# A change to a kernel

A Trainium2 kernel in Tile for eight cores. Each change is traced through the code before it is run; then its result is given, and at the end why.

## The inputs

From the reference program:

~~~python
kernel_name = 'mk_perceiver_d1_seqx_r2_4ba89f'
~~~

The reference program's inputs, by name, type and shape, before any split over the cores:

~~~text
x: bfloat16 [2, 512, 512]
ctx_1024: bfloat16 [2, 8192, 512]
L0_attn_Wq: bfloat16 [512, 512]
L0_attn_Wkv: bfloat16 [512, 128]
L0_attn_Wo: bfloat16 [512, 512]
L0_attn_norm_w: bfloat16 [512]
L0_attn_norm_b: bfloat16 [512]
L0_attn_out_norm_w: bfloat16 [512]
L0_attn_out_norm_b: bfloat16 [512]
L0_ffn_router_w: bfloat16 [8, 512]
L0_ffn_w_gate: bfloat16 [8, 1024, 512]
L0_ffn_w_up: bfloat16 [8, 1024, 512]
L0_ffn_w_down: bfloat16 [8, 512, 1024]
~~~

## The kernel

This version passes the check below.

~~~python
import concourse.bass as bass
from concourse import mybir
F32 = mybir.dt.float32
F16 = mybir.dt.float16
BF16 = mybir.dt.bfloat16
U32 = mybir.dt.uint32
ACT = mybir.ActivationFunctionType
ALU = mybir.AluOpType
AX = mybir.AxisListType
GROUPS = [list(range(8))]
EPS = 1e-5
NF = 8
def input_shard_spec():
    al = ("core_a", "core_b", "hbm")
    return {
        "ctx_1024": (None, al, None),
        "L0_ffn_w_gate": (None, al, None),
        "L0_ffn_w_up": (None, al, None),
        "L0_ffn_w_down": (None, None, al),
    }
def kernel(tc, ins, outs):
    nc = tc.nc
    x, ctx = ins["x"], ins["ctx_1024"]
    out = outs[0]
    pe, dve, act, pool = nc.tensor, nc.vector, nc.scalar, nc.gpsimd
    with (
        tc.sbuf_pool(name="cst", bufs=1) as cst,
        tc.sbuf_pool(name="wk", bufs=2) as wk,
        tc.sbuf_pool(name="sm", bufs=2) as sm,
        tc.psum_pool(name="ps", bufs=1) as ps,
    ):
        def G():
            return ps.tile([128, 512], F32, name="g", bufs=3)
        def PO():
            return ps.tile([128, 512], F32, name="po", bufs=2)
        def RT(shape=(128, 512), dt=F32):
            return ps.tile(list(shape), dt, name="r", bufs=2)
        def MT(shape=(128, 512), dt=F32):
            return ps.tile(list(shape), dt, name="m", bufs=1)
        xn = [cst.tile([128, 4, 512], BF16, name=f"xn{b}") for b in range(2)]
        cn = [[cst.tile([128, 4, 512], BF16, name=f"cn{b}{c}") for c in range(2)] for b in range(2)]
        ctxT = [[cst.tile([128, 4, 512], BF16, name=f"ctxT{c}" if b == 0 else f"ctxT1{c}") for c in range(2)] for b in range(2)]
        for k in range(4):
            nc.sync.dma_start(out=xn[0][:, k, :], in_=x[0, k * 128:(k + 1) * 128, :])
        def load_ctxT(b, c):
            nc.sync.dma_start_transpose(out=ctxT[b][c][:], in_=ctx[b, c * 512:(c + 1) * 512, :])
        def load_cn(b, c):
            nc.sync.dma_start(out=cn[b][c][:],
                              in_=ctx[b, c * 512:(c + 1) * 512, :].rearrange("(k p) d -> p k d", p=128))
        for c in range(2):
            load_ctxT(0, c)
            load_cn(0, c)
        load_ctxT(1, 0)
        load_ctxT(1, 1)
        warm = cst.tile([128, 512], BF16, name="warm")
        dve.memset(warm[:], 0.0)
        idb = cst.tile([128, 128], BF16, name="idb")
        idf = cst.tile([128, 128], F32, name="idf")
        for t in (idb, idf):
            pool.memset(t[:], 1.0)
            pool.affine_select(out=t[:], in_=t[:], compare_op=ALU.is_equal, fill=0.0, base=0,
                               pattern=[[-1, 128]], channel_multiplier=1)
        mhalf = cst.tile([128, 4], F32, name="mhalf")
        pool.memset(mhalf[:], -0.5)
        idh = cst.tile([128, 128], F16, name="idh")
        pool.tensor_copy(out=idh[:], in_=idf[:])
        onesf = cst.tile([128, 128], F32, name="onesf")
        pool.memset(onesf[:], 1.0)
        onesh = cst.tile([64, 128], F16, name="onesh")
        pool.memset(onesh[:], 1.0)
        nw = cst.tile([128, 4], F32, name="nw")
        nb = cst.tile([128, 4], F32, name="nb")
        rwT = cst.tile([128, 4, 8], F32, name="rwT")
        csr = cst.tile([128, 8], F32, name="csr")
        def warmup(n):
            t = G()
            for i in range(n):
                pe.matmul(t[:], warm[:, 0:128], warm[:], start=True, stop=True)
        def stats(src, eps1, mul, n):
            st = sm.tile([64, 6], F32, name="st" + n)
            dve.bn_stats(out=st[:], in_=src)
            mv = sm.tile([64, 2], F32, name="mv" + n)
            dve.bn_aggr(out=mv[:], in_=st[:])
            r = sm.tile([64, 1], F32, name="r" + n)
            dve.tensor_scalar(out=r[:], in0=mv[:, 1:2], scalar1=mul, scalar2=eps1, op0=ALU.mult, op1=ALU.add)
            pool.tensor_tensor(out=r[:], in0=r[:], in1=mhalf[0:64, 0:1], op=ALU.pow)
            return mv, r
        recv = [cst.tile([128, 4, 512], F32, name=f"recv{b}") for b in range(2)]
        kva = [cst.tile([68, 4, 8, 16], F16, name=f"kva{b}") for b in range(2)]
        vv = [cst.tile([128, 4, 64], F16, name=f"vv{b}") for b in range(2)]
        hsa = [cst.tile([128, 8, 4, 64], BF16, name=f"hsa{b}") for b in range(2)]
        wba = [recv[b][:].rearrange("p a f -> p (a f)").bitcast(F16)
               .rearrange("p (r e t) -> p r e t", r=8, e=8) for b in range(2)]
        yr = [[cst.tile([128, 8, 2, 64], BF16, name=f"yr{b}{i}") for i in range(2)] for b in range(2)]
        fa = [[hsa[b][64 * i:64 * i + 64].rearrange("p r k t -> p r (k t)") for i in range(2)] for b in range(2)]
        ones_col = cst.tile([128, 1], F16, name="ones_col")
        pool.memset(ones_col[:], 1.0)
        for b in range(2):
            pool.memset(kva[b][64:68], 1.0)
        shared = [t[:] for t in recv + vv + hsa + yr[0] + yr[1]] + [t[0:64] for t in kva]
        xT = [cst.tile([128, 4, 512], BF16, name="xT", bufs=2) for b in range(2)]
        rbm = [cst.tile([128, 2, 512], F32, name=f"rbm{b}") for b in range(2)]
        def prep(b):
            for k in range(4):
                tp = (G if b == 0 else PO)() if False else ps.tile([128, 4, 128], BF16, name="r" if k % 2 else "po", bufs=2)
                for j in range(4):
                    pe.transpose(tp[:, j, :], xn[b][:, k, j * 128:(j + 1) * 128], idb[:])
                if b == 0 or k % 2 == 0:
                    act.copy(out=xT[b][:, :, k * 128:(k + 1) * 128], in_=tp[:])
                else:
                    dve.tensor_copy(out=xT[b][:, :, k * 128:(k + 1) * 128], in_=tp[:])
            mv4 = cst.tile([128, 4, 2], F32, name=f"mv4{b}")
            for k in range(4):
                st = sm.tile([128, 6], F32, name=f"sta{k}", bufs=2)
                dve.bn_stats(out=st[:], in_=xn[b][:, k, :])
                dve.bn_aggr(out=mv4[:, k, :], in_=st[:])
            rm = cst.tile([128, 4, 2], F32, name=f"rm{b}")
            dve.tensor_scalar(out=rm[:, :, 0], in0=mv4[:, :, 1], scalar1=EPS, scalar2=None, op0=ALU.add)
            pool.tensor_tensor(out=rm[:, :, 0], in0=rm[:, :, 0], in1=mhalf[:], op=ALU.pow)
            dve.tensor_tensor(out=rm[:, :, 1], in0=mv4[:, :, 0], in1=rm[:, :, 0], op=ALU.mult)
            for s in range(2):
                dg = wk.tile([128, 4, 128], F32, name="dg", bufs=1)
                (dve if b == 0 else pool).tensor_tensor(
                    out=dg[:], in0=idf[:].unsqueeze(1).broadcast_to((128, 4, 128)),
                    in1=rm[:, :, s].unsqueeze(2).broadcast_to((128, 4, 128)), op=ALU.mult)
                pb = ps.tile([128, 512], F32, name="r", bufs=2)
                pe.matmul(pb[:], onesf[:], dg[:].rearrange("p a b -> p (a b)"), start=True, stop=True)
                (act.copy if s else dve.tensor_copy)(out=rbm[b][:, s, :], in_=pb[:])
        def small_transposes():
            tp = MT((128, 2, 4), BF16)
            for i, nme in enumerate(("norm_w", "norm_b")):
                pe.transpose(tp[:, i, :], rows[nme][:], idb[:4, :4])
            dve.tensor_copy(out=nw[:], in_=tp[:, 0, :])
            dve.tensor_copy(out=nb[:], in_=tp[:, 1, :])
            tp = MT((128, 4, 8), BF16)
            for k in range(4):
                pe.transpose(tp[:, k, :], rw[:, k * 128:(k + 1) * 128], idb[:8, :8])
            dve.tensor_copy(out=rwT[:], in_=tp[:])
            pc = MT((128, 8))
            for k in range(4):
                pe.matmul(pc[:], onesf[:], rwT[:, k, :], start=(k == 0), stop=(k == 3))
            dve.tensor_copy(out=csr[:], in_=pc[:])
        def weight_transposes():
            n_ = 0
            for n in ("gate", "up", "down"):
                for e in range(8):
                    tp = ps.tile([128, 4, 128], BF16, name="g", bufs=3)
                    src = wnat[n, e // 4]
                    for j in range(4):
                        pe.transpose(tp[:, j, :], src[:, e % 4, j * 128:(j + 1) * 128], idb[:])
                    if n == "down":
                        o = wdT[e // 4][:, e % 4, :].rearrange("p (j f) -> p j f", j=4)
                    else:
                        o = (wgT if n == "gate" else wuT)[:, :, e * 128:(e + 1) * 128]
                    act.copy(out=o, in_=tp[:]) if n_ % 2 else dve.tensor_copy(out=o, in_=tp[:])
                    n_ += 1
        def gemms(cc, b, sems):
            hT = cst.tile([128, NF, 512], F16, name="hT", bufs=2)
            cs = cst.tile([128, NF], F32, name=f"cs{b}")
            po = {}
            def gemm2(k, f):
                if f == 0:
                    po[k] = PO()
                pe.matmul(po[k][:], hT[:, f, k * 128:(k + 1) * 128], cn[b][f // 4][:, f % 4, :], start=(f == 0), stop=(f == NF - 1))
            def send(k):
                pt = wk.tile([128, 512], F32, name=f"pt{k}", bufs=1)
                dve.scalar_tensor_tensor(out=pt[:], in0=xn[b][:, k, :], scalar=0.125, in1=po[k][:], op0=ALU.mult, op1=ALU.add)
                inc = cc.remote_dma_broadcast_einops(
                    recv[b][:, k, :], pt[:], remote_sem=sems[k], rearrange="R (S p) f -> S (R p) f")
                cc.wait_inc(sems[k], inc, acquire=[recv[b][:, k, :]])
            LAG = 3
            for f in range(NF):
                pg = G()
                for k in range(4):
                    pe.matmul(pg[:], ctxT[b][f // 4][:, k, (f % 4) * 128:(f % 4 + 1) * 128], xT[b][:, k, :],
                              start=(k == 0), stop=(k == 3))
                scr = wk.tile([128, 512], BF16, name="scr", bufs=2)
                act.activation(out=scr[:], in_=cn[b][f // 4][:, f % 4, :], func=ACT.Copy, scale=-1.0, accum_out=cs[:, f:f + 1])
                u = wk.tile([128, 512], F32, name="u", bufs=4)
                dve.tensor_tensor(out=u[:], in0=pg[:], in1=rbm[b][:, 0, :], op=ALU.mult)
                xx = wk.tile([128, 512], F16, name="xx", bufs=4)
                dve.scalar_tensor_tensor(out=xx[:], in0=rbm[b][:, 1, :], scalar=cs[:, f:f + 1], in1=u[:], op0=ALU.mult, op1=ALU.add)
                g = wk.tile([128, 512], F16, name="g", bufs=4)
                act.activation(out=g[:], in_=xx[:], func=ACT.Gelu_apprx_tanh)
                pool.tensor_tensor(out=hT[:, f, :], in0=g[:], in1=xx[:], op=ALU.mult)
                if f >= LAG:
                    for k in range(2):
                        gemm2(k, f - LAG)
            for k in range(2):
                for f in range(NF - LAG, NF):
                    gemm2(k, f)
                send(k)
            for k in range(2, 4):
                for f in range(NF):
                    gemm2(k, f)
                send(k)
        x2 = [cst.tile([64, 512], F32, name=f"x2{b}") for b in range(2)]
        def attention(cc, b, sems):
            nmd = cst.tile([128, 4, 4], F16, name=f"nmd{b}")
            pool.memset(nmd[:], 0.0)
            x1p = MT((64, 512))
            for k in range(4):
                pe.matmul(x1p[:], sel[:, k].rearrange("p a c -> p (a c)"), recv[b][:, k, :], start=(k == 0), stop=(k == 3))
            mv, r = stats(x1p[:], EPS * EPS, 1.0 + EPS, f"b{b}")
            z0 = wk.tile([64, 512], F16, name="z0", bufs=1)
            dve.tensor_scalar(out=z0[:], in0=x1p[:], scalar1=mv[:, 0:1], scalar2=r[:], op0=ALU.subtract, op1=ALU.mult)
            x1 = wk.tile([64, 512], F32, name="x1", bufs=1)
            act.copy(out=x1[:], in_=x1p[:])
            xb = wk.tile([64, 512], F32, name="xb", bufs=1)
            pool.tensor_tensor(out=xb[:], in0=x1[:], in1=onb[:], op=ALU.add)
            zT = wk.tile([128, 4, 64], F16, name="zT", bufs=1)
            tz = RT((128, 4, 64), F16)
            for k in range(4):
                pe.transpose(tz[:, k, :], z0[:, k * 128:(k + 1) * 128], idh[0:64, 0:64])
            for k in range(4):
                if k % 2 == 0:
                    dve.tensor_scalar(out=zT[:, k, :], in0=tz[:, k, :], scalar1=nw[:, k:k + 1], scalar2=nb[:, k:k + 1],
                                      op0=ALU.mult, op1=ALU.add)
                else:
                    act.activation(out=zT[:, k, :], in_=tz[:, k, :], func=ACT.Identity, scale=nw[:, k:k + 1],
                                   bias=nb[:, k:k + 1])
            pk = MT((64, 2, 64))
            for k in range(4):
                pe.matmul(pk[:, 0, :], wkv[:, k, 0:64], zT[:, k, :], start=(k == 0), stop=(k == 3))
            for k in range(4):
                pe.matmul(pk[:, 1, :], zT[:, k, :], wkv[:, k, 64:128], start=(k == 0), stop=(k == 3))
            kk = wk.tile([64, 64], F16, name="kk", bufs=1)
            act.copy(out=kk[:], in_=pk[:, 0, :])
            vk = wk.tile([64, 64], F16, name="vk", bufs=1)
            dve.tensor_copy(out=vk[:], in_=pk[:, 1, :])
            i0 = cc.remote_dma_broadcast_einops(kva[b][0:64], kk[:].rearrange("p (j t) -> p j t", j=4), remote_sem=sems[0], repeat="R p j t -> S p j R t")
            cc.wait_inc(sems[0], i0, acquire=[kva[b][0:64]])
            i1 = cc.remote_dma_broadcast_einops(vv[b][:], vk[:].rearrange_multi_partition("(j p) f -> j p f", j=4), remote_sem=sems[1],
                                                repeat="R j p f -> S (R p) j f")
            cc.wait_inc(sems[1], i1, acquire=[vv[b][:]])
            qTa = cst.tile([68, 8, 64], F16, name=f"qTa{b}")
            pq = RT((128, 4, 64))
            for c in range(4):
                for k in range(4):
                    pe.matmul(pq[:, c, :], wq[:, k, c * 128:(c + 1) * 128], zT[:, k, :], start=(k == 0), stop=(k == 3))
            dve.tensor_scalar(out=qTa[0:64, 0::2, :], in0=pq[0:64], scalar1=0.125, scalar2=None, op0=ALU.mult)
            act.activation(out=qTa[0:64, 1::2, :], in_=pq[64:128], func=ACT.Copy, scale=0.125)
            for hp in range(4):
                s = RT()
                pe.matmul(s[:], qTa[0:64, 2 * hp:2 * hp + 2, :].rearrange("p a t -> p (a t)"),
                          kva[b][0:64].rearrange("p j r t -> p (j r t)"), start=True, stop=True)
                dve.tensor_reduce(out=nmd[:, hp, hp:hp + 1], in_=s[:], axis=AX.X, op=ALU.max, negate=True)
            nmT = MT((4, 4, 128))
            for hp in range(4):
                pe.matmul(nmT[:, hp, :], nmd[:, hp, :], idh[:], start=True, stop=True)
            act.copy(out=qTa[64:68].rearrange("p (c a) t -> p c (a t)", c=4), in_=nmT[:])
            pav = MT((128, 4, 65))
            for j in range(4):
                st = RT()
                pe.matmul(st[:], kva[b][:, j].rearrange("p r t -> p (r t)"),
                          qTa[:].rearrange("p h t -> p (h t)"), start=True, stop=True)
                p = wk.tile([128, 512], F16, name="p", bufs=4)
                act.activation(out=p[:], in_=st[:], func=ACT.Exp)
                for hp in range(4):
                    pe.matmul(pav[:, hp, 0:64], p[:, hp * 128:(hp + 1) * 128], vv[b][:, j, :],
                              start=(j == 0 and hp == 0), stop=False, skip_group_check=True)
                    pe.matmul(pav[:, hp, 64:65], p[:, hp * 128:(hp + 1) * 128], ones_col[:],
                              start=False, stop=(j == 3 and hp == 3), skip_group_check=True)
            rl = sm.tile([128, 4], F32, name="rl")
            dve.reciprocal(out=rl[:], in_=pav[:, :, 64])
            on = wk.tile([128, 4, 64], F16, name="on", bufs=1)
            dve.tensor_tensor(out=on[:], in0=pav[:, :, 0:64], in1=rl[:].unsqueeze(2).broadcast_to((128, 4, 64)), op=ALU.mult)
            to = RT((64, 4, 128), F16)
            for hp in range(4):
                pe.transpose(to[:, hp, :], on[:, hp, :], idh[:])
            oT = wk.tile([128, 4, 64], F16, name="oT", bufs=1)
            dve.tensor_copy(out=oT[0:64], in_=to[:, :, 0:64])
            act.copy(out=oT[64:128], in_=to[:, :, 64:128])
            po = RT((64, 512))
            for c in range(4):
                pe.matmul(po[:], oT[:, c, :], wo[:, c, :], start=(c == 0), stop=(c == 3))
            mv, r = stats(po[:], EPS, 1.0, f"c{b}")
            t = wk.tile([64, 512], F32, name="t", bufs=1)
            dve.scalar_tensor_tensor(out=t[:], in0=po[:], scalar=mv[:, 0:1], in1=onw[:], op0=ALU.subtract, op1=ALU.mult)
            dve.scalar_tensor_tensor(out=x2[b][:], in0=t[:], scalar=r[:], in1=xb[:], op0=ALU.mult, op1=ALU.add)
        def router(cc, b, sems):
            th = MT((128, 4, 64))
            for k in range(4):
                pe.transpose(th[:, k, :], x2[b][:, k * 128:(k + 1) * 128], idf[0:64, 0:64])
            mv, r = stats(x2[b][:], EPS, 1.0, f"d{b}")
            hs = wk.tile([64, 512], BF16, name="hs", bufs=1)
            dve.tensor_scalar(out=hs[:], in0=x2[b][:], scalar1=mv[:, 0:1], scalar2=r[:], op0=ALU.subtract, op1=ALU.mult)
            x2T = wk.tile([128, 4, 64], F32, name="x2T", bufs=1)
            act.copy(out=x2T[:], in_=th[:])
            tb = RT((128, 4, 64), BF16)
            for k in range(4):
                pe.transpose(tb[:, k, :], hs[:, k * 128:(k + 1) * 128], idb[0:64, 0:64])
            hsb = wk.tile([128, 4, 64], BF16, name="hsb", bufs=1)
            act.copy(out=hsb[:], in_=tb[:])
            i0 = cc.remote_dma_broadcast_einops(hsa[b][:], hsb[:], remote_sem=sems[0], repeat="R p k t -> S p R k t")
            cc.wait_inc(sems[0], i0, acquire=[hsa[b][:]])
            pl = MT((64, 8))
            for k in range(4):
                pe.matmul(pl[:], x2T[:, k, :], rwT[:, k, :], start=(k == 0), stop=(k == 3))
            lg = sm.tile([64, 8], F32, name="lg")
            dve.scalar_tensor_tensor(out=lg[:], in0=csr[0:64], scalar=mv[:, 0:1], in1=pl[:], op0=ALU.mult, op1=ALU.subtract)
            dve.tensor_scalar(out=lg[:], in0=lg[:], scalar1=r[:], scalar2=-1.0, op0=ALU.mult, op1=ALU.mult)
            top = sm.tile([64, 8], F32, name="top")
            dve.max(out=top[:], in_=lg[:])
            ix = sm.tile([64, 8], U32, name="ix")
            dve.max_index(out=ix[:], in_max=top[:], in_values=lg[:])
            ixf = sm.tile([64, 2], F32, name="ixf")
            dve.tensor_copy(out=ixf[:], in_=ix[:, 0:2])
            S28 = (64, 2, 8)
            lg2 = lg[:].unsqueeze(1).broadcast_to(S28)
            tm2 = top[:, 0:2].unsqueeze(2).broadcast_to(S28)
            oh = sm.tile([64, 2, 8], F32, name="oh")
            dve.tensor_tensor(out=oh[:], in0=iota8[0:64].unsqueeze(1).broadcast_to(S28),
                              in1=ixf[:].unsqueeze(2).broadcast_to(S28), op=ALU.is_equal)
            d = sm.tile([64, 2, 8], F32, name="d")
            dve.tensor_tensor(out=d[:], in0=lg2, in1=tm2, op=ALU.subtract)
            e = sm.tile([64, 2, 8], F32, name="e")
            dve.tensor_scalar(out=e[:], in0=d[:], scalar1=0.0, scalar2=None, op0=ALU.min)
            act.activation(out=e[:], in_=e[:], func=ACT.Exp)
            fa_ = sm.tile([64, 2, 8], F32, name="fa_")
            dve.scalar_tensor_tensor(out=fa_[:], in0=lg2, scalar=-1.0, in1=tm2, op0=ALU.mult, op1=ALU.max)
            kp = sm.tile([64, 2, 8], F32, name="kp")
            dve.scalar_tensor_tensor(out=kp[:], in0=fa_[:], scalar=-0.02, in1=d[:], op0=ALU.mult, op1=ALU.is_le)
            dve.scalar_tensor_tensor(out=kp[:, 1], in0=oh[:, 0], scalar=1.0, in1=kp[:, 1], op0=ALU.is_lt, op1=ALU.mult)
            dve.tensor_tensor(out=e[:], in0=e[:], in1=kp[:], op=ALU.mult)
            sg = sm.tile([64, 2], F32, name="sg")
            dve.tensor_reduce(out=sg[:], in_=e[:], axis=AX.X, op=ALU.add)
            dve.tensor_scalar(out=sg[:], in0=sg[:], scalar1=2.0, scalar2=None, op0=ALU.mult)
            dve.reciprocal(out=sg[:], in_=sg[:])
            W = sm.tile([64, 8], F32, name="W")
            dve.tensor_scalar(out=W[:], in0=oh[:, 0], scalar1=sg[:, 0:1], scalar2=None, op0=ALU.mult)
            dve.scalar_tensor_tensor(out=W[:], in0=oh[:, 1], scalar=sg[:, 1:2], in1=W[:], op0=ALU.mult, op1=ALU.add)
            dw = wk.tile([64, 8, 64], F16, name="dw", bufs=1)
            dve.tensor_tensor(out=dw[:], in0=idh[0:64, 0:64].unsqueeze(1).broadcast_to((64, 8, 64)),
                              in1=W[:].unsqueeze(2).broadcast_to((64, 8, 64)), op=ALU.mult)
            pw = RT()
            pe.matmul(pw[:], onesh[:], dw[:].rearrange("p e t -> p (e t)"), start=True, stop=True)
            wb = wk.tile([128, 8, 64], F16, name="wb", bufs=1)
            act.copy(out=wb[:].rearrange("p e t -> p (e t)"), in_=pw[:])
            i1 = cc.remote_dma_broadcast_einops(wba[b], wb[:], remote_sem=sems[1], repeat="R p e t -> S p R e t")
            cc.wait_inc(sems[1], i1, acquire=[wba[b]])
        def moe(cc, b, sems):
            ha = cst.tile([128, 8, 512], BF16, name="hT", bufs=2)
            for e in range(8):
                pg, pu = G(), PO()
                for w_, p_ in ((wgT, pg), (wuT, pu)):
                    for k in range(4):
                        pe.matmul(p_[:].rearrange("p (r t) -> p r t", r=8), w_[:, k, e * 128:(e + 1) * 128],
                                  hsa[b][:, :, k, :], start=(k == 0), stop=(k == 3))
                th = wk.tile([128, 512], F32, name="th", bufs=2)
                act.activation(out=th[:], in_=pg[:], func=ACT.Tanh, scale=0.5)
                a = wk.tile([128, 512], F32, name="u", bufs=4)
                dve.scalar_tensor_tensor(out=a[:], in0=th[:], scalar=1.0, in1=pg[:], op0=ALU.add, op1=ALU.mult)
                m = wk.tile([128, 512], F32, name="m", bufs=2)
                dve.tensor_tensor(out=m[:], in0=a[:], in1=pu[:], op=ALU.mult)
                pool.tensor_tensor(out=ha[:, e, :].rearrange("p (r t) -> p r t", r=8), in0=m[:].rearrange("p (r t) -> p r t", r=8),
                                   in1=wba[b][:, :, e, :], op=ALU.mult)
            for i in range(2):
                ys = wk.tile([128, 8, 2, 64], BF16, name=f"ys{i}", bufs=1)
                for jj in range(2):
                    j = 2 * i + jj
                    py = (PO if j % 2 == 0 else G)()
                    for e in range(8):
                        pe.matmul(py[:], wdT[e // 4][:, e % 4, j * 128:(j + 1) * 128], ha[:, e, :], start=(e == 0), stop=(e == 7))
                    act.copy(out=ys[:, :, jj, :], in_=py[:].rearrange("p (r t) -> p r t", r=8))
                inc = cc.remote_dma_broadcast_einops(yr[b][i][:], ys[:], remote_sem=sems[i], rearrange="R p S j t -> S p R j t")
                cc.wait_inc(sems[i], inc, acquire=[yr[b][i][:]])
        ov = out.rearrange("b (k r i) d -> b k i r d", k=4, r=8)
        def home(cc, b, sems):
            for i in range(2):
                pz = RT((64, 256))
                for jj in range(2):
                    for R in range(8):
                        pe.matmul(pz[:, jj * 128:(jj + 1) * 128], yr[b][i][:, R, jj, :], idb[:], start=(R == 0), stop=(R == 7),
                                  skip_group_check=True)
                fo = wk.tile([64, 256], BF16, name=f"fo{i}", bufs=1)
                c_ = slice(i * 256, (i + 1) * 256)
                dve.tensor_tensor(out=fo[:], in0=pz[:], in1=x2[b][:, c_], op=ALU.add)
                inc = cc.remote_dma_broadcast_einops(fa[b][i], fo[:], remote_sem=sems[i], repeat="R p f -> S p R f")
                cc.wait_inc(sems[i], inc, acquire=[fa[b][i]])
                for k in range(4):
                    (nc.sync if k % 2 == 0 else nc.scalar).dma_start(out=ov[b, k][:, :, c_], in_=fa[b][i][k * 16:(k + 1) * 16])
        with tc.collective(replica_groups=GROUPS, shared_outs=shared, sems=24) as cc:
            S = list(cc.sems)
            for k in range(4):
                nc.sync.dma_start(out=xn[1][:, k, :], in_=x[1, k * 128:(k + 1) * 128, :])
            load_cn(1, 0)
            load_cn(1, 1)
            rows = {}
            for i, n in enumerate(["norm_w", "norm_b"]):
                t = cst.tile([4, 128], BF16, name=n + "r")
                nc.sync.dma_start(out=t[:], in_=ins["L0_attn_" + n].rearrange("(k p) -> k p", p=128))
                rows[n] = t
            rw = cst.tile([8, 512], BF16, name="rw")
            nc.sync.dma_start(out=rw[:], in_=ins["L0_ffn_router_w"][:, :])
            wkv = cst.tile([128, 4, 128], BF16, name="wkv")
            nc.sync.dma_start(out=wkv[:], in_=ins["L0_attn_Wkv"].rearrange("(k p) d -> p k d", p=128))
            wq = cst.tile([128, 4, 512], BF16, name="wq")
            nc.sync.dma_start(out=wq[:], in_=ins["L0_attn_Wq"].rearrange("(k p) d -> p k d", p=128))
            onw = cst.tile([64, 512], BF16, name="onw")
            nc.sync.dma_start(out=onw[:], in_=ins["L0_attn_out_norm_w"].rearrange("(o d) -> o d", o=1).broadcast_to((64, 512)))
            onb = cst.tile([64, 512], BF16, name="onb")
            nc.sync.dma_start(out=onb[:], in_=ins["L0_attn_out_norm_b"].rearrange("(o d) -> o d", o=1).broadcast_to((64, 512)))
            wo = cst.tile([128, 4, 512], BF16, name="wo")
            nc.sync.dma_start(out=wo[:], in_=ins["L0_attn_Wo"].rearrange("(k p) d -> p k d", p=128))
            warmup(5)
            prep(0)
            sel = cst.tile([128, 4, 4, 16], F32, name="sel")
            pool.memset(sel[:], 0.0)
            selm = cst.tile([128, 16], F32, name="selm")
            dve.tensor_reduce(out=selm[:], in_=idf[:].rearrange("p (r i) -> p i r", r=8), axis=AX.X, op=ALU.add)
            for k in range(4):
                pool.tensor_copy(out=sel[:, k, k, :], in_=selm[:])
            iota8 = cst.tile([128, 8], F32, name="iota8")
            pool.iota(iota8[:], pattern=[[1, 8]], base=0, channel_multiplier=0, allow_small_or_imprecise_dtypes=True)
            gemms(cc, 0, S[0:4])
            prep(1)
            small_transposes()
            attention(cc, 0, S[4:6])
            wnat = {}
            for n, tags in (("gate", ("ctxT0", "ctxT1")), ("up", ("cn00", "cn01")), ("down", ("xn0", "rbm0"))):
                for c in range(2):
                    t = cst.tile([128, 4, 512], BF16, name=tags[c])
                    for e in range(4):
                        w_ = ins["L0_ffn_w_" + n][c * 4 + e]
                        if n == "down":
                            nc.sync.dma_start(out=t[:, e, :].rearrange("p (j f) -> p j f", j=4),
                                              in_=w_.rearrange("(j p) f -> p j f", p=128))
                        else:
                            nc.sync.dma_start(out=t[:, e, :], in_=w_)
                    wnat[n, c] = t
            gemms(cc, 1, S[6:10])
            wdT = [cst.tile([128, 4, 512], BF16, name="xT", bufs=2) for i in range(2)]
            wgT = cst.tile([128, 4, 1024], BF16, name="wgT")
            wuT = cst.tile([128, 4, 1024], BF16, name="wuT")
            weight_transposes()
            with tc.high_priority():
                router(cc, 0, S[10:12])
            attention(cc, 1, S[12:14])
            router(cc, 1, S[14:16])
            moe(cc, 0, S[16:18])
            home(cc, 0, S[18:20])
            moe(cc, 1, S[20:22])
            home(cc, 1, S[22:24])
~~~

## The check

Each version is built for the chip and then run in the instruction-level simulator with its race detector on. The run must end, and the outputs must be finite and agree with the reference within bounds. A version can fail by a data race, a semaphore race, a deadlock, NaN or inf, wrong values, a read of memory that it has not written, or a refusal by the build. The simulator fills memory that was never written with NaN and refuses most reads of bytes that still belong to an earlier tile. Tile gives a tile its slot at its first write; tiles of one tag take their slots in the order in which the code first writes them, while other ready work may be reordered; a deadlock over slots is found when the kernel is built.

## Change 1, to the kernel above

~~~diff
--- before.py
+++ after.py
@@ -66,7 +66,7 @@
         pool.tensor_copy(out=idh[:], in_=idf[:])
         onesf = cst.tile([128, 128], F32, name="onesf")
         pool.memset(onesf[:], 1.0)
-        onesh = cst.tile([64, 128], F16, name="onesh")
+        onesh = cst.tile([128, 128], F16, name="onesh")
         pool.memset(onesh[:], 1.0)
         nw = cst.tile([128, 4], F32, name="nw")
         nb = cst.tile([128, 4], F32, name="nb")
@@ -100,32 +100,51 @@
         shared = [t[:] for t in recv + vv + hsa + yr[0] + yr[1]] + [t[0:64] for t in kva]
         xT = [cst.tile([128, 4, 512], BF16, name="xT", bufs=2) for b in range(2)]
         rbm = [cst.tile([128, 2, 512], F32, name=f"rbm{b}") for b in range(2)]
-        def prep(b):
-            for k in range(4):
-                tp = (G if b == 0 else PO)() if False else ps.tile([128, 4, 128], BF16, name="r" if k % 2 else "po", bufs=2)
-                for j in range(4):
-                    pe.transpose(tp[:, j, :], xn[b][:, k, j * 128:(j + 1) * 128], idb[:])
-                if b == 0 or k % 2 == 0:
-                    act.copy(out=xT[b][:, :, k * 128:(k + 1) * 128], in_=tp[:])
-                else:
-                    dve.tensor_copy(out=xT[b][:, :, k * 128:(k + 1) * 128], in_=tp[:])
+        def prep_x(b, k):
+            tp = ps.tile([128, 4, 128], BF16, name="r" if k % 2 or b else "po", bufs=2)
+            for j in range(4):
+                pe.transpose(tp[:, j, :], xn[b][:, k, j * 128:(j + 1) * 128], idb[:])
+            act.copy(out=xT[b][:, :, k * 128:(k + 1) * 128], in_=tp[:])
+        def prep_stats(b, rm):
             mv4 = cst.tile([128, 4, 2], F32, name=f"mv4{b}")
             for k in range(4):
                 st = sm.tile([128, 6], F32, name=f"sta{k}", bufs=2)
                 dve.bn_stats(out=st[:], in_=xn[b][:, k, :])
                 dve.bn_aggr(out=mv4[:, k, :], in_=st[:])
-            rm = cst.tile([128, 4, 2], F32, name=f"rm{b}")
-            dve.tensor_scalar(out=rm[:, :, 0], in0=mv4[:, :, 1], scalar1=EPS, scalar2=None, op0=ALU.add)
-            pool.tensor_tensor(out=rm[:, :, 0], in0=rm[:, :, 0], in1=mhalf[:], op=ALU.pow)
-            dve.tensor_tensor(out=rm[:, :, 1], in0=mv4[:, :, 0], in1=rm[:, :, 0], op=ALU.mult)
+            rf = cst.tile([128, 2, 4], F32, name=f"rf{b}")
+            dve.tensor_scalar(out=rf[:, 0, :], in0=mv4[:, :, 1], scalar1=EPS, scalar2=None, op0=ALU.add)
+            pool.tensor_tensor(out=rf[:, 0, :], in0=rf[:, 0, :], in1=mhalf[:], op=ALU.pow)
+            dve.tensor_tensor(out=rf[:, 1, :], in0=mv4[:, :, 0], in1=rf[:, 0, :], op=ALU.mult)
+            dve.tensor_copy(out=rm[:, 0], in_=rf[:])
+            dve.tensor_tensor(out=rm[:, 1], in0=rf[:], in1=rm[:, 0], op=ALU.subtract)
+        def prep_diag(b, rm, s):
+            dg = []
+            for i in range(2):
+                t = wk.tile([128, 4, 128], F16, name="dg", bufs=4)
+                dve.tensor_tensor(out=t[:], in0=idh[:].unsqueeze(1).broadcast_to((128, 4, 128)),
+                                  in1=rm[:, i, s, :].unsqueeze(2).broadcast_to((128, 4, 128)), op=ALU.mult)
+                dg.append(t)
+            return dg
+        def prep_bc(b, s, dg):
+            pb = ps.tile([128, 512], F32, name="r", bufs=2)
+            for i in range(2):
+                pe.matmul(pb[:], onesh[:], dg[i][:].rearrange("p a b -> p (a b)"), start=(i == 0), stop=(i == 1))
+            (act.copy if s else dve.tensor_copy)(out=rbm[b][:, s, :], in_=pb[:])
+        def rm_tile(b):
+            return cst.tile([128, 2, 2, 4], F16, name=f"rm{b}")
+        def prep1():
+            rm = rm_tile(1)
+            prep_x(1, 0)
+            prep_x(1, 1)
+            yield 1
+            prep_x(1, 2)
+            prep_x(1, 3)
+            prep_stats(1, rm)
+            dg = [prep_diag(1, rm, s) for s in range(2)]
+            yield 8
             for s in range(2):
-                dg = wk.tile([128, 4, 128], F32, name="dg", bufs=1)
-                (dve if b == 0 else pool).tensor_tensor(
-                    out=dg[:], in0=idf[:].unsqueeze(1).broadcast_to((128, 4, 128)),
-                    in1=rm[:, :, s].unsqueeze(2).broadcast_to((128, 4, 128)), op=ALU.mult)
-                pb = ps.tile([128, 512], F32, name="r", bufs=2)
-                pe.matmul(pb[:], onesf[:], dg[:].rearrange("p a b -> p (a b)"), start=True, stop=True)
-                (act.copy if s else dve.tensor_copy)(out=rbm[b][:, s, :], in_=pb[:])
+                prep_bc(1, s, dg[s])
+            yield 0
         def small_transposes():
             tp = MT((128, 2, 4), BF16)
             for i, nme in enumerate(("norm_w", "norm_b")):
@@ -154,10 +173,12 @@
                         o = (wgT if n == "gate" else wuT)[:, :, e * 128:(e + 1) * 128]
                     act.copy(out=o, in_=tp[:]) if n_ % 2 else dve.tensor_copy(out=o, in_=tp[:])
                     n_ += 1
+                    yield
         def gemms(cc, b, sems):
             hT = cst.tile([128, NF, 512], F16, name="hT", bufs=2)
             cs = cst.tile([128, NF], F32, name=f"cs{b}")
             po = {}
+            later = []
             def gemm2(k, f):
                 if f == 0:
                     po[k] = PO()
@@ -174,33 +195,46 @@
                 for k in range(4):
                     pe.matmul(pg[:], ctxT[b][f // 4][:, k, (f % 4) * 128:(f % 4 + 1) * 128], xT[b][:, k, :],
                               start=(k == 0), stop=(k == 3))
-                scr = wk.tile([128, 512], BF16, name="scr", bufs=2)
+                    if k == 1:
+                        yield
+                scr = wk.tile([128, 512], BF16, name="scr", bufs=1)
                 act.activation(out=scr[:], in_=cn[b][f // 4][:, f % 4, :], func=ACT.Copy, scale=-1.0, accum_out=cs[:, f:f + 1])
+                if b == 0 and f == 1:
+                    for s in range(2):
+                        prep_bc(0, s, dg0[s])
                 u = wk.tile([128, 512], F32, name="u", bufs=4)
-                dve.tensor_tensor(out=u[:], in0=pg[:], in1=rbm[b][:, 0, :], op=ALU.mult)
                 xx = wk.tile([128, 512], F16, name="xx", bufs=4)
-                dve.scalar_tensor_tensor(out=xx[:], in0=rbm[b][:, 1, :], scalar=cs[:, f:f + 1], in1=u[:], op0=ALU.mult, op1=ALU.add)
                 g = wk.tile([128, 512], F16, name="g", bufs=4)
-                act.activation(out=g[:], in_=xx[:], func=ACT.Gelu_apprx_tanh)
-                pool.tensor_tensor(out=hT[:, f, :], in0=g[:], in1=xx[:], op=ALU.mult)
+                later.append((f, pg, u, xx, g))
+                if b == 1 or f >= 1:
+                    for (f_, pg_, u_, xx_, g_) in later:
+                        dve.tensor_tensor(out=u_[:], in0=pg_[:], in1=rbm[b][:, 0, :], op=ALU.mult)
+                        dve.scalar_tensor_tensor(out=xx_[:], in0=rbm[b][:, 1, :], scalar=cs[:, f_:f_ + 1], in1=u_[:],
+                                                 op0=ALU.mult, op1=ALU.add)
+                        act.activation(out=g_[:], in_=xx_[:], func=ACT.Gelu_apprx_tanh)
+                        pool.tensor_tensor(out=hT[:, f_, :], in0=g_[:], in1=xx_[:], op=ALU.mult)
+                    later.clear()
+                yield
                 if f >= LAG:
                     for k in range(2):
                         gemm2(k, f - LAG)
-            for k in range(2):
-                for f in range(NF - LAG, NF):
-                    gemm2(k, f)
-                send(k)
-            for k in range(2, 4):
-                for f in range(NF):
-                    gemm2(k, f)
-                send(k)
+                    yield
+            rest = [(k, f) for k in range(2) for f in range(NF - LAG, NF)] + [(k, f) for k in range(2, 4) for f in range(NF)]
+            for i, (k, f) in enumerate(rest):
+                gemm2(k, f)
+                if f == NF - 1:
+                    send(k)
+                if i % 2 == 1:
+                    yield
         x2 = [cst.tile([64, 512], F32, name=f"x2{b}") for b in range(2)]
         def attention(cc, b, sems):
             nmd = cst.tile([128, 4, 4], F16, name=f"nmd{b}")
             pool.memset(nmd[:], 0.0)
-            x1p = MT((64, 512))
+            x1p = MT((64, 512)) if b == 0 else ps.tile([64, 512], F32, name="po", bufs=2)
             for k in range(4):
                 pe.matmul(x1p[:], sel[:, k].rearrange("p a c -> p (a c)"), recv[b][:, k, :], start=(k == 0), stop=(k == 3))
+                if k >= 1 and k < 3:
+                    yield SUMGAP[b][k - 1]
             mv, r = stats(x1p[:], EPS * EPS, 1.0 + EPS, f"b{b}")
             z0 = wk.tile([64, 512], F16, name="z0", bufs=1)
             dve.tensor_scalar(out=z0[:], in0=x1p[:], scalar1=mv[:, 0:1], scalar2=r[:], op0=ALU.subtract, op1=ALU.mult)
@@ -209,6 +243,7 @@
             xb = wk.tile([64, 512], F32, name="xb", bufs=1)
             pool.tensor_tensor(out=xb[:], in0=x1[:], in1=onb[:], op=ALU.add)
             zT = wk.tile([128, 4, 64], F16, name="zT", bufs=1)
+            yield 4
             tz = RT((128, 4, 64), F16)
             for k in range(4):
                 pe.transpose(tz[:, k, :], z0[:, k * 128:(k + 1) * 128], idh[0:64, 0:64])
@@ -219,6 +254,7 @@
                 else:
                     act.activation(out=zT[:, k, :], in_=tz[:, k, :], func=ACT.Identity, scale=nw[:, k:k + 1],
                                    bias=nb[:, k:k + 1])
+            yield 2
             pk = MT((64, 2, 64))
             for k in range(4):
                 pe.matmul(pk[:, 0, :], wkv[:, k, 0:64], zT[:, k, :], start=(k == 0), stop=(k == 3))
@@ -240,37 +276,58 @@
                     pe.matmul(pq[:, c, :], wq[:, k, c * 128:(c + 1) * 128], zT[:, k, :], start=(k == 0), stop=(k == 3))
             dve.tensor_scalar(out=qTa[0:64, 0::2, :], in0=pq[0:64], scalar1=0.125, scalar2=None, op0=ALU.mult)
             act.activation(out=qTa[0:64, 1::2, :], in_=pq[64:128], func=ACT.Copy, scale=0.125)
+            yield 5
             for hp in range(4):
+                if hp == 2:
+                    yield 2
                 s = RT()
                 pe.matmul(s[:], qTa[0:64, 2 * hp:2 * hp + 2, :].rearrange("p a t -> p (a t)"),
                           kva[b][0:64].rearrange("p j r t -> p (j r t)"), start=True, stop=True)
                 dve.tensor_reduce(out=nmd[:, hp, hp:hp + 1], in_=s[:], axis=AX.X, op=ALU.max, negate=True)
+            yield 3
             nmT = MT((4, 4, 128))
             for hp in range(4):
                 pe.matmul(nmT[:, hp, :], nmd[:, hp, :], idh[:], start=True, stop=True)
             act.copy(out=qTa[64:68].rearrange("p (c a) t -> p c (a t)", c=4), in_=nmT[:])
+            yield 2
             pav = MT((128, 4, 65))
-            for j in range(4):
+            pj = []
+            def scores(j):
                 st = RT()
                 pe.matmul(st[:], kva[b][:, j].rearrange("p r t -> p (r t)"),
                           qTa[:].rearrange("p h t -> p (h t)"), start=True, stop=True)
                 p = wk.tile([128, 512], F16, name="p", bufs=4)
                 act.activation(out=p[:], in_=st[:], func=ACT.Exp)
+                pj.append(p)
+            def av(j):
                 for hp in range(4):
-                    pe.matmul(pav[:, hp, 0:64], p[:, hp * 128:(hp + 1) * 128], vv[b][:, j, :],
+                    pe.matmul(pav[:, hp, 0:64], pj[j][:, hp * 128:(hp + 1) * 128], vv[b][:, j, :],
                               start=(j == 0 and hp == 0), stop=False, skip_group_check=True)
-                    pe.matmul(pav[:, hp, 64:65], p[:, hp * 128:(hp + 1) * 128], ones_col[:],
+                    pe.matmul(pav[:, hp, 64:65], pj[j][:, hp * 128:(hp + 1) * 128], ones_col[:],
                               start=False, stop=(j == 3 and hp == 3), skip_group_check=True)
+            scores(0)
+            scores(1)
+            yield 2
+            scores(2)
+            scores(3)
+            av(0)
+            yield 2
+            av(1)
+            av(2)
+            yield 1
+            av(3)
             rl = sm.tile([128, 4], F32, name="rl")
             dve.reciprocal(out=rl[:], in_=pav[:, :, 64])
             on = wk.tile([128, 4, 64], F16, name="on", bufs=1)
             dve.tensor_tensor(out=on[:], in0=pav[:, :, 0:64], in1=rl[:].unsqueeze(2).broadcast_to((128, 4, 64)), op=ALU.mult)
+            yield 2
             to = RT((64, 4, 128), F16)
             for hp in range(4):
                 pe.transpose(to[:, hp, :], on[:, hp, :], idh[:])
             oT = wk.tile([128, 4, 64], F16, name="oT", bufs=1)
             dve.tensor_copy(out=oT[0:64], in_=to[:, :, 0:64])
             act.copy(out=oT[64:128], in_=to[:, :, 64:128])
+            yield 2
             po = RT((64, 512))
             for c in range(4):
                 pe.matmul(po[:], oT[:, c, :], wo[:, c, :], start=(c == 0), stop=(c == 3))
@@ -278,6 +335,7 @@
             t = wk.tile([64, 512], F32, name="t", bufs=1)
             dve.scalar_tensor_tensor(out=t[:], in0=po[:], scalar=mv[:, 0:1], in1=onw[:], op0=ALU.subtract, op1=ALU.mult)
             dve.scalar_tensor_tensor(out=x2[b][:], in0=t[:], scalar=r[:], in1=xb[:], op0=ALU.mult, op1=ALU.add)
+            yield 4
         def router(cc, b, sems):
             th = MT((128, 4, 64))
             for k in range(4):
@@ -287,6 +345,7 @@
             dve.tensor_scalar(out=hs[:], in0=x2[b][:], scalar1=mv[:, 0:1], scalar2=r[:], op0=ALU.subtract, op1=ALU.mult)
             x2T = wk.tile([128, 4, 64], F32, name="x2T", bufs=1)
             act.copy(out=x2T[:], in_=th[:])
+            yield 3
             tb = RT((128, 4, 64), BF16)
             for k in range(4):
                 pe.transpose(tb[:, k, :], hs[:, k * 128:(k + 1) * 128], idb[0:64, 0:64])
@@ -333,12 +392,14 @@
             dw = wk.tile([64, 8, 64], F16, name="dw", bufs=1)
             dve.tensor_tensor(out=dw[:], in0=idh[0:64, 0:64].unsqueeze(1).broadcast_to((64, 8, 64)),
                               in1=W[:].unsqueeze(2).broadcast_to((64, 8, 64)), op=ALU.mult)
+            yield 5
             pw = RT()
-            pe.matmul(pw[:], onesh[:], dw[:].rearrange("p e t -> p (e t)"), start=True, stop=True)
+            pe.matmul(pw[:], onesh[0:64, :], dw[:].rearrange("p e t -> p (e t)"), start=True, stop=True)
             wb = wk.tile([128, 8, 64], F16, name="wb", bufs=1)
             act.copy(out=wb[:].rearrange("p e t -> p (e t)"), in_=pw[:])
             i1 = cc.remote_dma_broadcast_einops(wba[b], wb[:], remote_sem=sems[1], repeat="R p e t -> S p R e t")
             cc.wait_inc(sems[1], i1, acquire=[wba[b]])
+            yield 0
         def moe(cc, b, sems):
             ha = cst.tile([128, 8, 512], BF16, name="hT", bufs=2)
             for e in range(8):
@@ -347,6 +408,8 @@
                     for k in range(4):
                         pe.matmul(p_[:].rearrange("p (r t) -> p r t", r=8), w_[:, k, e * 128:(e + 1) * 128],
                                   hsa[b][:, :, k, :], start=(k == 0), stop=(k == 3))
+                        if k % 2:
+                            yield
                 th = wk.tile([128, 512], F32, name="th", bufs=2)
                 act.activation(out=th[:], in_=pg[:], func=ACT.Tanh, scale=0.5)
                 a = wk.tile([128, 512], F32, name="u", bufs=4)
@@ -357,17 +420,26 @@
                                    in1=wba[b][:, :, e, :], op=ALU.mult)
             for i in range(2):
                 ys = wk.tile([128, 8, 2, 64], BF16, name=f"ys{i}", bufs=1)
-                for jj in range(2):
+                py = [PO(), G()]
+                def down(jj, e):
                     j = 2 * i + jj
-                    py = (PO if j % 2 == 0 else G)()
-                    for e in range(8):
-                        pe.matmul(py[:], wdT[e // 4][:, e % 4, j * 128:(j + 1) * 128], ha[:, e, :], start=(e == 0), stop=(e == 7))
-                    act.copy(out=ys[:, :, jj, :], in_=py[:].rearrange("p (r t) -> p r t", r=8))
-                inc = cc.remote_dma_broadcast_einops(yr[b][i][:], ys[:], remote_sem=sems[i], rearrange="R p S j t -> S p R j t")
-                cc.wait_inc(sems[i], inc, acquire=[yr[b][i][:]])
+                    pe.matmul(py[jj][:], wdT[e // 4][:, e % 4, j * 128:(j + 1) * 128], ha[:, e, :], start=(e == 0), stop=(e == 7))
+                order = [(0, e) for e in range(8)] + [(1, e) for e in range(8)]
+                if i == 0:
+                    order = [(0, e) for e in range(7)] + [(1, e) for e in range(7)] + [(0, 7), (1, 7)]
+                for n_, (jj, e) in enumerate(order):
+                    down(jj, e)
+                    if e == 7:
+                        act.copy(out=ys[:, :, jj, :], in_=py[jj][:].rearrange("p (r t) -> p r t", r=8))
+                    if n_ == 15:
+                        inc = cc.remote_dma_broadcast_einops(yr[b][i][:], ys[:], remote_sem=sems[i], rearrange="R p S j t -> S p R j t")
+                        cc.wait_inc(sems[i], inc, acquire=[yr[b][i][:]])
+                    if n_ % 2:
+                        yield
         ov = out.rearrange("b (k r i) d -> b k i r d", k=4, r=8)
         def home(cc, b, sems):
             for i in range(2):
+                yield 8 if i == 0 else 6
                 pz = RT((64, 256))
                 for jj in range(2):
                     for R in range(8):
@@ -379,7 +451,7 @@
                 inc = cc.remote_dma_broadcast_einops(fa[b][i], fo[:], remote_sem=sems[i], repeat="R p f -> S p R f")
                 cc.wait_inc(sems[i], inc, acquire=[fa[b][i]])
                 for k in range(4):
-                    (nc.sync if k % 2 == 0 else nc.scalar).dma_start(out=ov[b, k][:, :, c_], in_=fa[b][i][k * 16:(k + 1) * 16])
+                    (nc.sync if k % 2 == 0 or b == 0 else nc.scalar).dma_start(out=ov[b, k][:, :, c_], in_=fa[b][i][k * 16:(k + 1) * 16])
         with tc.collective(replica_groups=GROUPS, shared_outs=shared, sems=24) as cc:
             S = list(cc.sems)
             for k in range(4):
@@ -403,8 +475,6 @@
             nc.sync.dma_start(out=onb[:], in_=ins["L0_attn_out_norm_b"].rearrange("(o d) -> o d", o=1).broadcast_to((64, 512)))
             wo = cst.tile([128, 4, 512], BF16, name="wo")
             nc.sync.dma_start(out=wo[:], in_=ins["L0_attn_Wo"].rearrange("(k p) d -> p k d", p=128))
-            warmup(5)
-            prep(0)
             sel = cst.tile([128, 4, 4, 16], F32, name="sel")
             pool.memset(sel[:], 0.0)
             selm = cst.tile([128, 16], F32, name="selm")
@@ -413,32 +483,48 @@
                 pool.tensor_copy(out=sel[:, k, k, :], in_=selm[:])
             iota8 = cst.tile([128, 8], F32, name="iota8")
             pool.iota(iota8[:], pattern=[[1, 8]], base=0, channel_multiplier=0, allow_small_or_imprecise_dtypes=True)
-            gemms(cc, 0, S[0:4])
-            prep(1)
-            small_transposes()
-            attention(cc, 0, S[4:6])
-            wnat = {}
-            for n, tags in (("gate", ("ctxT0", "ctxT1")), ("up", ("cn00", "cn01")), ("down", ("xn0", "rbm0"))):
-                for c in range(2):
-                    t = cst.tile([128, 4, 512], BF16, name=tags[c])
-                    for e in range(4):
-                        w_ = ins["L0_ffn_w_" + n][c * 4 + e]
-                        if n == "down":
-                            nc.sync.dma_start(out=t[:, e, :].rearrange("p (j f) -> p j f", j=4),
-                                              in_=w_.rearrange("(j p) f -> p j f", p=128))
-                        else:
-                            nc.sync.dma_start(out=t[:, e, :], in_=w_)
-                    wnat[n, c] = t
-            gemms(cc, 1, S[6:10])
-            wdT = [cst.tile([128, 4, 512], BF16, name="xT", bufs=2) for i in range(2)]
-            wgT = cst.tile([128, 4, 1024], BF16, name="wgT")
-            wuT = cst.tile([128, 4, 1024], BF16, name="wuT")
-            weight_transposes()
-            with tc.high_priority():
-                router(cc, 0, S[10:12])
-            attention(cc, 1, S[12:14])
-            router(cc, 1, S[14:16])
-            moe(cc, 0, S[16:18])
-            home(cc, 0, S[18:20])
-            moe(cc, 1, S[20:22])
-            home(cc, 1, S[22:24])
+            def run(main, side=None, cnt=0, flush=False):
+                for _ in main:
+                    cnt -= 1
+                    while side is not None and cnt <= 0:
+                        cnt = next(side, 1 << 30)
+                if flush:
+                    for _ in side:
+                        pass
+                return cnt
+            def both(*gens):
+                for g in gens:
+                    yield from g
+            SUMGAP = [[2, 3], [1, 1]]
+            with tc.manual_schedule():
+                warmup(5)
+                rm0 = rm_tile(0)
+                for k in range(4):
+                    prep_x(0, k)
+                prep_stats(0, rm0)
+                dg0 = [prep_diag(0, rm0, s) for s in range(2)]
+                run(gemms(cc, 0, S[0:4]), prep1(), 20)
+                small_transposes()
+                wnat = {}
+                for n, tags in (("gate", ("ctxT0", "ctxT1")), ("up", ("cn00", "cn01")), ("down", ("xn0", "rbm0"))):
+                    for c in range(2):
+                        t = cst.tile([128, 4, 512], BF16, name=tags[c])
+                        for e in range(4):
+                            w_ = ins["L0_ffn_w_" + n][c * 4 + e]
+                            if n == "down":
+                                nc.sync.dma_start(out=t[:, e, :].rearrange("p (j f) -> p j f", j=4),
+                                                  in_=w_.rearrange("(j p) f -> p j f", p=128))
+                            else:
+                                nc.sync.dma_start(out=t[:, e, :], in_=w_)
+                        wnat[n, c] = t
+                a0 = both(attention(cc, 0, S[4:6]), router(cc, 0, S[10:12]))
+                left = run(gemms(cc, 1, S[6:10]), a0, 3)
+                wdT = [cst.tile([128, 4, 512], BF16, name="xT", bufs=2) for i in range(2)]
+                wgT = cst.tile([128, 4, 1024], BF16, name="wgT")
+                wuT = cst.tile([128, 4, 1024], BF16, name="wuT")
+                run(weight_transposes(), a0, left, flush=True)
+                a1 = both(attention(cc, 1, S[12:14]), router(cc, 1, S[14:16]))
+                run(moe(cc, 0, S[16:18]), a1, 0, flush=True)
+                h0 = home(cc, 0, S[18:20])
+                run(moe(cc, 1, S[20:22]), h0, 0, flush=True)
+                run(home(cc, 1, S[22:24]))
~~~

### Trace

1. Hunks in order.
 - `onesh` grows from 64 to 128 partitions, still 256 bytes per partition.
 - `prep` becomes `prep_x`, `prep_stats`, `prep_diag`, `prep_bc`, `rm_tile` and generator `prep1`. Tags touched: `r`, `po`, `dg` (now 4 fp16 slots), `rm{b}` (fp16 [128,2,2,4]), new `rf{b}`.
 - `weight_transposes`, `gemms`, `attention`, `router`, `moe` and `home` become generators. `scr` drops to one slot; `later` delays the f=0 chain for b=0; `x1p` for b=1 moves from tag `m` to `po`; `scores`/`av` split the attention loop; the down-projection order changes.
 - `home(0)` output DMAs all go on sync.
 - The driver: `run`, `both`, `SUMGAP`, `tc.manual_schedule()`, with `high_priority` gone.

2. Fp16 split. `rm[:, 0]` takes `rf` rounded to fp16; `rm[:, 1]` takes `rf - rm[:, 0]`. Both are [128,2,4], matching `rf`. `prep_diag` indexes `rm[:, i, s, :]`, four columns, broadcast over 128. Is precision lost? `pe.matmul(pb[:], onesh[:], dg[i]...)` sums one nonzero per column, and i=0 and i=1 accumulate in fp32 with start on i=0, stop on i=1. The high and low halves restore about 22 bits for values near one, and the residue error for small means stays at the fp16 subnormal step. Values hold. `onesh` is fully set by `pool.memset(onesh[:], 1.0)`, and the router's K=64 product reads `onesh[0:64, :]`, matching `dw` on 64 partitions.

3. Does `prep1` finish, since that `run` has no flush? Yields in `gemms`: f=0..2 give 2 each (6), f=3..7 give 3 each (15), total 21. `rest` has 6+16=22 entries, 11 yields; total 32. With `cnt`=20, the side starts at yield 20 (k=0,1), then at 21 (k=2,3, stats, diagonals), and its `yield 8` puts `prep_bc` at yield 29. `yield 0` leaves cnt at 0, so the `while` exhausts the generator at once. 29 is at most 32, so `xT[1]` and `rbm[1]` are written before `gemms(cc, 1, ...)`.

4. Delayed chain for b=0. At f=0 the tuple waits in `later`; at f=1 `prep_bc(0, s, dg0[s])` is emitted first, then both entries run. `rbm[0]` is therefore written before its read. The first reader of `hT[:, 0]` is `gemm2(k, 0)` at f=3. PSUM tag `g` has 3 slots; the warmup tile and pg0, pg1 fit, and pg0 is read before pg2 is written. `dg0` is an enclosing local assigned before `run(gemms...)` starts.

5. `dg` slots. Batch 0 writes four tiles, all read by `prep_bc(0)` at f=1. Batch 1 writes four more at yield 21, after those readers. Within a batch exactly four are live. No slot cycle.

6. PSUM tags: g 3 + po 2 + r 2 + m 1 = 8 banks. A slot cycle needs a tile first written while an older holder still has later-emitted accesses.
 - `gemms(0)` with `prep1`: the side uses only `r`; the main side's `r` use ended at f=1. `po[0]`, `po[1]` live until `send(0)`, `send(1)`; `po[2]` is first written after both sends are emitted.
 - `gemms(1)` with a0: main uses `g` and `po`; side uses `r` and `m` (`x1p` is `MT` for b=0). Disjoint. Inside the side, each `m` tile (x1p, pk, nmT, pav, th, pl) has its last read emitted before the next is written. The `small_transposes` ones end earlier.
 - `scores(0)` and `scores(1)` fill the two `r` slots, each drained by its Exp. `p` has 4 slots and `av` consumes all four.

7. Does `x1p` in `po` block `moe(0)`? First main yield (pg k=1): side writes x1p k=0,1, `yield 1`. Second main yield (pg k=3): k=2, `yield 1`. Main then writes pu for e=0 k=0,1 in the other slot. Third yield: k=3, `stats`, `z0`, `act.copy(out=x1...)`, then `yield 4`. All x1p accesses precede the next expert's `PO()` write at e=1, so even strict rotation finds its reader emitted. Closed.

8. a0 across two mains. Side calls in `gemms(1)` fall at yields 3, 5, 8, 12, 14, 19, 21, 24, 26, 28, 30, 31; the last returns 2, and one remaining yield leaves 1. `weight_transposes` continues with `left`=1: calls at 1, 3, 7, 10, 15 of 24; the last is the weight broadcast. `hsa[0]` and `wba[0]` are both issued and acquired before `moe(0)`. a1 and h0 are flushed too.

9. Accumulation under interleaving. `x1p`, `pav` and `pz` pause while main matmuls run. The Trainium skill's PSUM page says `first_mm` clears its own bank and written quadrants only; the main tiles are other banks. In `moe`, i=0 interleaves `py[0]` (`PO`) and `py[1]` (`G`), separate banks; each starts at e=0, stops at e=7. `ys` is copied at n_=14 and n_=15, and the send follows at n_=15.

10. Reused SBUF tags. `wnat` takes `ctxT0`, `ctxT1`, `cn00`, `cn01`, `xn0`, `rbm0` after all of `gemms(0)` is emitted, so their readers are known; sizes are all 4096 bytes. `wdT` takes the `xT` slots after `gemms(1)`; `weight_transposes` writes them then. `ha` reuses `hT` slots after the gemms. `xb` of batch 0 is read at the `x2` line before a1 begins.

11. Cross-core aliases. `wba[b]` overlays `recv[b]`: could a fast core's weights arrive while another still sums `recv[b]`? The sender's router needs `kva` from all peers, and a peer sends `kk` only after its `x1p` has been consumed. `fa[b]` overlays `hsa[b]`: a sender's `fo` needs `yr` from all, and each `ys` needs every expert's `ha`, so the `hsa` reads are done. Every exchange has its own semaphore, S[0] to S[23], used once. Sends and waits come in the same sequence on every core; each wait follows its own core's matching send, so no circular wait appears. `home(0)` moving all stores to sync adds no dependency.

12. Space, with 32-byte padding. `cst`: 40960 (xn, cn, ctxT) + 3072 constants + 16384 recv + 19456 (kva, vv, hsa, yr) + 32 + 16384 (xT, rbm) + 192 (mv4, rm, rf) + 16448 (hT, cs) + 4096 x2 + 2112 + 12800 loads + 1120 + 16384 = 149440. `wk`: 29696 (dg, pt, scr, u, xx, g) + 13056 + 4608 + 13312 = 60672. `sm`: 2496. Total 212608 against about 212,800 (about 208 KiB: 224 KiB less the 16 KiB scratch given by the Trainium skill's SBUF page). About 200 bytes remain; the cut of `scr` to one slot is what makes it fit. Builder-owned constants are not printed, so a small risk stays.

13. `scr` with one slot: only ScalarE writes it and nothing reads it, so the write-after-write stays on one engine; `accum_out` goes to `cs`. Pool touches no PSUM in the new lines: `pow` works on `rf` in SBUF.

14. Weighing. No slot cycle, unwritten read or unordered alias was found. The riskiest new access is `x1p` in `po` beside `pu`, closed by the third side call of step 7 emitting all its reads before expert 1. The residual risk is the margin of about 200 bytes. The forecast is a pass.

Verdict before the run: it passes the check (chance of passing: 84 in 100).

### Result

The version passed the check.

## Why change 1 passed

A near version deadlocked:

~~~text
concourse.bass_interp.DeadlockException: Deadlock detected!
Tile po_393 (needed by I-394, InstMatmult from kernel.py::106) is waiting for a slot of tag 'po' (without tag= or offset=, a tile's tag is its name) of pool 'ps' (bufs=2); all of that tag's slots are held by po_326, po_328.
Tile cn00_520 (needed by I-521, InstDMACopy from kernel.py::517) is waiting for a slot of tag 'cn00' (without tag= or offset=, a tile's tag is its name) of pool 'cst' (bufs=1); all of that tag's slots are held by cn00_108.
If the tiles on a line above must be live at the same time, raise bufs= for their tag or give some of them another tag.
[cut]
~~~

From that version to this one:

~~~diff
--- before.py
+++ after.py
@@ -61,4 +61,6 @@
             pool.affine_select(out=t[:], in_=t[:], compare_op=ALU.is_equal, fill=0.0, base=0,
                                pattern=[[-1, 128]], channel_multiplier=1)
+        mhalf = cst.tile([128, 4], F32, name="mhalf")
+        pool.memset(mhalf[:], -0.5)
         idh = cst.tile([128, 128], F16, name="idh")
         pool.tensor_copy(out=idh[:], in_=idf[:])
@@ -81,8 +83,6 @@
             dve.bn_aggr(out=mv[:], in_=st[:])
             r = sm.tile([64, 1], F32, name="r" + n)
-            if mul != 1.0:
-                dve.tensor_scalar(out=r[:], in0=mv[:, 1:2], scalar1=mul, scalar2=None, op0=ALU.mult)
-            dve.tensor_scalar(out=r[:], in0=r[:] if mul != 1.0 else mv[:, 1:2], scalar1=eps1, scalar2=-0.5,
-                              op0=ALU.add, op1=ALU.pow)
+            dve.tensor_scalar(out=r[:], in0=mv[:, 1:2], scalar1=mul, scalar2=eps1, op0=ALU.mult, op1=ALU.add)
+            pool.tensor_tensor(out=r[:], in0=r[:], in1=mhalf[0:64, 0:1], op=ALU.pow)
             return mv, r
         recv = [cst.tile([128, 4, 512], F32, name=f"recv{b}") for b in range(2)]
@@ -102,5 +102,5 @@
         rbm = [cst.tile([128, 2, 512], F32, name=f"rbm{b}") for b in range(2)]
         def prep_x(b, k):
-            tp = ps.tile([128, 4, 128], BF16, name="r" if k % 2 else "po", bufs=2)
+            tp = ps.tile([128, 4, 128], BF16, name="r" if k % 2 or b else "po", bufs=2)
             for j in range(4):
                 pe.transpose(tp[:, j, :], xn[b][:, k, j * 128:(j + 1) * 128], idb[:])
@@ -113,5 +113,6 @@
                 dve.bn_aggr(out=mv4[:, k, :], in_=st[:])
             rf = cst.tile([128, 2, 4], F32, name=f"rf{b}")
-            dve.tensor_scalar(out=rf[:, 0, :], in0=mv4[:, :, 1], scalar1=EPS, scalar2=-0.5, op0=ALU.add, op1=ALU.pow)
+            dve.tensor_scalar(out=rf[:, 0, :], in0=mv4[:, :, 1], scalar1=EPS, scalar2=None, op0=ALU.add)
+            pool.tensor_tensor(out=rf[:, 0, :], in0=rf[:, 0, :], in1=mhalf[:], op=ALU.pow)
             dve.tensor_tensor(out=rf[:, 1, :], in0=mv4[:, :, 0], in1=rf[:, 0, :], op=ALU.mult)
             dve.tensor_copy(out=rm[:, 0], in_=rf[:])
~~~

The place most easily broken is `prep_x(1, k)`, issued inside `gemms(cc, 0, ...)`. The side starts at main yield 20, in the f=7 trip, when `po[0]` and `po[1]` have held both `po` slots since f=3. Their last readers are `send(0)` and `send(1)`, emitted later, after more PE matmuls. The line that keeps it right is `name="r" if k % 2 or b else "po"`: with b=1 every transpose tile takes `r`, whose earlier readers are already emitted.

The near version had `name="r" if k % 2 else "po"`, so k=0 and k=2 asked for `po`. Its message says po_393, needed by a matmult, waits with both slots held by po_326 and po_328. The message names line 106, which by the hunk `@@ -102,5 +102,5 @@` is the `pe.transpose` of `prep_x`. With po_326 and po_328 as `po[0]` and `po[1]`, counting tiles and instructions onward through f=7 gives the `prep_x(1, 0)` tile exactly number 393. The other lines that differ move `pow` to Pool and add `mhalf` in SBUF; none of them asks for a `po` tile. The remaining `gemm2` matmuls that lead to the sends stand behind that transpose in the written order. The `cn00` line is likely a consequence: the `wnat` load waits for `gemm2` readers of `cn[0][0]`.

The rule comes from the message and the check's text: a tile waits until a slot of its tag is free, and where the written order is kept, as it appears to be under `tc.manual_schedule()`, a release that needs matmuls standing behind the waiter on the same engine never comes. This deadlock yields no program, so nothing reaches a chip.

The trace in hindsight. Step 6 decided it: "the side uses only `r`" while `po[0]` and `po[1]` live until their sends. Step 3 gives the matching count: 21 + 11 = 32 yields, side calls at 20, 21 and 29.

Step 9 is false in one phrase, "`x1p`, `pav` and `pz` pause": `home` yields only before each `pz` is made, so the 16 matmuls of each `pz` run without a pause; nothing turned on it.

The space total recounts to 149440 + 60672 + 2496 = 212608, leaving about 200 bytes. The pass settles that doubt for this build, builder-owned constants included. Step 6's order rests on `tc.manual_schedule()`, whose body is not printed.

To carry over. When a generator interleaves side work into a main loop under a manual order, list at each side call which PSUM tag slots the main loop still holds, and check that no side tile asks for a tag whose slots are all held with releases that need work standing behind that tile on the same engine.
